# A change to a kernel

A Trainium2 kernel in raw Bass. Each change is traced through the code before it is run; then its result is given, and at the end why.

## The inputs

From the reference program:

~~~python
kernel_name = 'mk_prb_d1_jaxref_r4_88d2cc'
~~~

The reference program's inputs, by name, type and shape:

~~~text
L0_attn_x: float32 [16, 512, 256]
L0_attn_Wq: float32 [256, 256]
L0_attn_Wk: float32 [256, 256]
L0_attn_Wv: float32 [256, 256]
L0_attn_Wo: float32 [256, 256]
L0_attn_qn_w: float32 [16]
L0_attn_kn_w: float32 [16]
L0_ffn_centroids: float32 [8, 256]
L0_ffn_ln_g: float32 [256]
L0_ffn_ln_b: float32 [256]
L0_ffn_w1: float32 [8, 256, 1024]
L0_ffn_b1: float32 [8, 1024]
L0_ffn_w2: float32 [8, 1024, 256]
L0_ffn_b2: float32 [8, 256]
~~~

## The kernel

This version passes the check below. Parts that the changes do not touch are left out, as marked.

~~~python
import numpy as np
import concourse.bass as bass
from concourse import mybir
from contextlib import ExitStack
F32 = mybir.dt.float32
F32R = mybir.dt.float32r
BF16 = mybir.dt.bfloat16
I32 = mybir.dt.int32
U32 = mybir.dt.uint32
ALU = mybir.AluOpType
ACT = mybir.ActivationFunctionType
AX = mybir.AxisListType
B, N, D = 16, 512, 256
H, DH = 16, 16
E, F = 8, 1024
# ... lines 16 to 18 left out
NT = T // P
CH = N // P
KD = D // P
HU = P // DH
NFC = F // P
LN_EPS = 1e-5
RMS_EPS = float(np.finfo(np.float32).eps)
# ... lines 26 to 33 stand in the diff
        self.nc, self.name, self.ctx, self.last = nc, name, ctx, last_stage
        self.queue, self.where, self.sems, self.per = {}, {}, {}, {}
        self.first = {}
        self.apart = set()
    def sem(self, name):
        if name not in self.sems:
            self.sems[name] = self.ctx.enter_context(self.nc.semaphore(f"{self.name}_{name}"))
            self.per[name] = 0
        return name
    def op(self, eng, fn, after=(), key=None, stage=1, group=""):
        if key is not None:
            s = self.sem(f"{eng}{group}")
            self.per[s] += 1
            assert key not in self.where, key
            self.where[key] = (s, self.per[s])
        self.queue.setdefault(eng, []).append((fn, tuple(after), key, stage, group, 1))
    def dma(self, eng, fns, after=(), key=None, stage=1, group=""):
        s = self.sem("dma_" + "_".join(map(str, key)) if isinstance(key, tuple) else f"dma_{key}")
        self.per[s] += 16 * len(fns)
        self.where[key] = (s, self.per[s])
        if eng == "gpsimd":
            self.first[s] = stage - 1
        def issue(e, it):
            for f in fns:
                f(e, it).then_inc(self.sems[s], 16)
            return None
        self.queue.setdefault(eng, []).append((issue, tuple(after), key, stage, group, 16 * len(fns)))
    def value(self, step, it):
        s, k = self.where[step]
        return self.sems[s], (it - self.first.get(s, -1)) * self.per[s] + k
    def wait(self, e, after, it, apart):
# ... lines 65 to 73 left out
    def body(self, eng, e, it, stages, groups):
# ... lines 75 to 81 left out
        for fn, after, key, stage, group, n in self.queue.get(eng, []):
# ... lines 83 to 91 left out
            for a in after:
# ... lines 93 to 96 left out
                if waited.get(s, (-9, 0)) < (-back, k):
                    waited[s] = (-back, k)
                    need.append(a)
            self.wait(e, need, it, eng in ("gpsimd", "sync") or key in self.apart)
            ins = fn(e, it)
            if key is not None and ins is not None:
                ins.then_inc(self.sems[self.where[key][0]], 1)
# ... lines 104 to 118 left out
def build(nc, a, out):
    x_rows = a["x"].rearrange("b n d -> (b n) d")
    x_batch = a["x"].rearrange("b (c p) d -> b p c d", p=P)
    attn_dram = nc.dram_tensor("attn_rows", (T, D), F32, kind="Internal").ap()
    order_dram = nc.dram_tensor("order", (T, 1), I32, kind="Internal").ap()
    parts_dram = nc.dram_tensor("parts", (2, 2, 2, P, N), F32, kind="Internal").ap()
    shift_dram = nc.dram_tensor("shifts", (2, HU * CH, P), F32, kind="Internal").ap()
    with ExitStack() as top:
        def sb(name, shape, dt, ctx=top):
            return ctx.enter_context(nc.sbuf_tensor(name, shape, dt))
        k = {}
        k["ident"] = sb("ident", [P, P], F32)
        k["gain"] = sb("gain", [P, KD], F32)
        k["offset"] = sb("offset", [P, KD], F32)
        k["eps_ln"] = sb("eps_ln", [P, CH], F32)
        k["half"] = sb("half", [P, CH], F32)
        k["mean"] = sb("mean", [P, NT], F32)
        k["rstd"] = sb("rstd", [P, NT], F32)
        k["tokens"] = sb("tokens", [P, NT], I32)
        k["slot_i"] = sb("slot_i", [P, NT], I32)
        with ExitStack() as mid:
            k["scores"] = sb("scores", [P, E, NT], F32, mid)
# ... lines 141 to 168 stand in the diff
            return ctx.enter_context(nc.sbuf_tensor(name, shape, dt))
        cent = sb("cent", [P, KD, E], F32)
        xb = [sb(f"s_x{r}", [P, CH, D], F32) for r in range(2)]
        xn = [sb(f"s_xn{r}", [P, CH, D], F32) for r in range(2)]
        z = [sb(f"s_z{r}", [P, CH, D], F32) for r in range(2)]
        normT = [sb(f"s_nT{r}", [P, KD, N], F32) for r in range(2)]
        small = [[sb(f"s_{n}{r}{i}", s, F32) for n, s in
                  (("st", [P, CH, 6]), ("mv", [P, CH, 2]), ("ve", [P, CH]), ("rs", [P, CH]))]
                 for r in range(2) for i in range(2)]
        turned = [[ctx.enter_context(nc.psum_tensor(f"s_t{r}{d}", [P, N], F32)) for d in range(KD)]
                  for r in range(2)]
        score = [ctx.enter_context(nc.psum_tensor(f"s_s{r}", [P, CH, E], F32)) for r in range(2)]
        s_const, s_pool = (ctx.enter_context(nc.semaphore(n)) for n in ("s_const", "s_pool"))
        with nc.Block() as block:
            @block.sync
            def _(e):
                loads = [(k["ident"][:, :], a["ident"]), (k["gain"][:, :], a["ln_g"]),
                         (k["offset"][:, :], a["ln_b"]), (k["tokens"][:, :], a["tokens"]),
                         (cent[:, :, :], a["centroids"])]
                for dst, src in loads:
                    e.dma_start(dst, src).then_inc(s_const, 16)
                e.wait_ge(s_const, 16 * len(loads))
            @block.gpsimd
            def _(e):
# ... lines 193 to 238 stand in the diff
        for (src, _, _), land in zip(jobs, raw):
            e.dma_start(land[:, :, :], src).then_inc(sem_load, 16)
        e.wait_ge(sem_load, 16 * len(jobs))
    @block.scalar
    def _(e):
        e.preload_act_table_set("natural_log_exp_and_others")
# ... lines 245 to 248 left out
    def _(e):
        for i, ((_, hi, lo), land) in enumerate(zip(jobs, raw)):
            e.wait_ge(sem_hi, i + 1)
            e.tensor_tensor(lo[:, :, :], land[:, :, :], hi[:, :, :].bitcast(F32), ALU.subtract).then_inc(sem_lo, 1)
def attention_and_routing(nc, a, x_batch, attn_dram, order_dram, parts_dram, shift_dram, k):
    G = 4
    VW = 32
    with ExitStack() as ctx:
        def sb(name, shape, dt):
            return ctx.enter_context(nc.sbuf_tensor(name, shape, dt))
        def ps(name, shape):
            return ctx.enter_context(nc.psum_tensor(name, shape, F32))
        ctx.enter_context(nc.allow_low_precision(reason="counts of at most NT tokens are exact in bfloat16"))
# ... lines 262 to 271 left out
        xb = sb("xb", [P, CH, D], F32)
        xn = sb("xn", [P, CH, D], F32)
# ... lines 274 to 291 left out
        steps_f = sb("steps_f", [P, STEPS], F32)
# ... lines 293 to 296 left out
        zadd = sb("zadd", [P, 1], U32)
        digit = sb("digit", [P, 1], F32)
# ... lines 299 to 309 left out
        tie = sb("tie", [P, NT], F32)
        sel = sb("sel", [P, NT], BF16)
        sel_i = sb("sel_i", [P, NT], I32)
        rank2 = sb("rank2", [P, NT], F32)
        slot = sb("slot", [P, NT], F32)
        base = sb("base", [P, 1], F32)
        lowest = sb("lowest", [P, 1], F32)
        S = [ps(f"S{i}", [P, 2, N]) for i in range(2)]
# ... lines 318 to 320 left out
        sems = [ctx.enter_context(nc.semaphore(n)) for n in ("a_ld", "a_hi", "a_lo", "a_c", "a_v", "a_t", "a_p", "a_f")]
# ... lines 322 to 325 left out
        with nc.Block() as block:
            @block.sync
            def _(e):
                loads = [(wo[:, :, :], a["wo"]), (headsum[:, :], a["headsum"]), (qk_w[:, :], a["qk_w"]),
                         (cand_bits[:, :, :], a["cand_bits"]), (steps_f[:, :], a["steps_f"])]
                for dst, src in loads:
                    e.dma_start(dst, src).then_inc(s_c, 16)
                e.wait_ge(s_c, 16 * len(loads))
            @block.vector
            def _(e):
# ... lines 336 to 347 left out
                e.scalar_tensor_tensor(wq_scale[:, :], qk_w[:, 0:1], SCALE, qk_w[:, 1:2], ALU.mult, ALU.mult).then_inc(s_v, 1)
# ... lines 349 to 353 left out
            def _(e):
                e.memset(below[:, :], 1.0).then_inc(s_p, 1)
                e.wait_ge(s_p, 1)
                e.affine_select(out=below[:, :], in_=below[:, :], compare_op=ALU.is_ge, fill=0.0,
                                base=-1, pattern=[[1, P]], channel_multiplier=-1).then_inc(s_p, 1)
# ... lines 359 to 362 left out
        ph = Phase(nc, "a", ctx, 2)
        job_release = []
        def job(fill, after, key, release, stage=1):
            j = len(job_release)
            free = ("prev", job_release_tail[j % 2]) if j < 2 else job_release[j - 2]
            job_release.append(release)
# ... lines 369 to 375 stand in the diff
            ph.dma("sync", [lambda e, it: e.dma_start(xb[:, :, :], x_batch[batch(it, 0)])],
                   [("prev", ("xn",))], ("x",), 0)
        def norm_x():
            def fn(e, it):
                b = batch(it, 0)
                for c in range(CH):
                    ins = e.tensor_scalar(xn[:, c, :], xb[:, c, :], k["mean"][:, bass.ds(CH * b + c, 1)],
                                          k["rstd"][:, bass.ds(CH * b + c, 1)], ALU.subtract, ALU.mult)
                return ins
            ph.op("vector", fn, [("x",), ("prev", ("xturn", KD - 1))], ("xn",), 0)
        def turn_x(d):
            def fn(e, it, bank):
                for c in range(CH):
                    ins = e.transpose(bank[:, c * P:(c + 1) * P], xn[:, c, d * P:(d + 1) * P], k["ident"][:, :])
                return ins
            bank = job(fn, [("xn",)], ("xturn", d), ("xlo", d), 0)
            ph.op("scalar", lambda e, it: e.activation(xT[0][:, d, :], bank[:, :], ACT.Copy),
                  [("xturn", d), ("vproj", 1)], ("xhi", d), 0)
            ph.op("vector", lambda e, it: e.tensor_tensor(xT[1][:, d, :], bank[:, :], xT[0][:, d, :].bitcast(F32), ALU.subtract),
                  [("xhi", d)], ("xlo", d), 0)
# ... lines 396 to 398 left out
        def project(n, u, stage):
            def fn(e, it, bank):
                for i, (d, (pw, px)) in enumerate((d, pr) for d in range(KD) for pr in PRODUCTS):
                    ins = e.matmul(bank[:, :], w[n][pw][:, d, u * P:(u + 1) * P], xT[px][:, d, :],
                                   start=(i == 0), stop=(i == KD * len(PRODUCTS) - 1))
                return ins
            bank = job(fn, ready_x(u), (n, "proj", u), (n, "raw", u), stage)
            ph.op("vector", lambda e, it: e.tensor_copy(raw[n][:, :], bank[:, :]), [(n, "proj", u)], (n, "raw", u), stage)
            ph.op("gpsimd", lambda e, it: e.tensor_tensor(sq[n][:, :], raw[n][:, :], raw[n][:, :], ALU.mult),
                  [(n, "raw", u)], (n, "sq", u), stage)
        def rms(n, u, stage):
            bank = job(lambda e, it, bank: e.matmul(bank[:, :], headsum[:, :], sq[n][:, :], start=True, stop=True),
                       [(n, "sq", u)], (n, "ms", u), (n, "ln", u), stage)
            ph.op("scalar", lambda e, it: e.activation(inv[n][:, :], bank[:, :], ACT.Ln, bias=eps_rms[:, 0:1], scale=1.0 / DH),
                  [(n, "ms", u)], (n, "ln", u), stage)
            ph.op("scalar", lambda e, it: e.activation(inv[n][:, :], inv[n][:, :], ACT.Exp, scale=-0.5),
                  [(n, "ln", u)], (n, "inv", u), stage)
        def parts(n, u, stage):
            weight = wq_scale[:, 0:1] if n == "q" else 1.0
            ph.op("vector", lambda e, it: e.scalar_tensor_tensor(full[n][:, :], raw[n][:, :], weight, inv[n][:, :], ALU.mult, ALU.mult),
                  [(n, "inv", u), ("prev", (n, "lo", 0)) if u else (n, "lo", 1)], (n, "full", u), stage)
            out_before = ("prev", (n, "out", 0)) if u else (n, "out", 1)
            ph.op("vector", lambda e, it: e.tensor_copy(part[n][0][:, :], full[n][:, :]),
                  [(n, "full", u), out_before], (n, "hi", u), stage)
            ph.op("gpsimd", lambda e, it: e.tensor_tensor(part[n][1][:, :], full[n][:, :], part[n][0][:, :].bitcast(F32), ALU.subtract),
                  [(n, "hi", u)], (n, "lo", u), stage)
            i = "qk".index(n)
            ph.dma("sync", [lambda e, it, p=p: e.dma_start(parts_dram[u, i, p], part[n][p][:, :].bitcast(F32)) for p in range(2)],
                   [(n, "lo", u), ("prev", (n, "stack", u))], (n, "out", u), stage)
            order = (0, 0, 1) if n == "q" else (0, 1, 0)
            src = parts_dram[u, i].rearrange("s (h d) n -> s d h n", d=DH)
            last = ("qk_done", u)
            free = ("prev", last) if u == 1 or stage else last
            ph.dma("sync", [lambda e, it, r=r, p=p: e.dma_start(stack[n][u][r * DH:(r + 1) * DH, :, :].bitcast(F32), src[p])
                            for r, p in enumerate(order)],
                   [(n, "out", u), free], (n, "stack", u), stage)
        def project_v(u, stage):
            def fn(e, it, bank):
                for c in range(CH):
                    for i, (d, (px, pw)) in enumerate((d, pr) for d in range(KD) for pr in PRODUCTS):
                        ins = e.matmul(bank[:, c * P:(c + 1) * P], xT[px][:, d, c * P:(c + 1) * P],
                                       w["v"][pw][:, d, u * P:(u + 1) * P],
                                       start=(i == 0), stop=(i == KD * len(PRODUCTS) - 1))
                return ins
            bank = job(fn, ready_x(u), ("vproj", u), ("v", u), stage)
            busy = ("prev", ("pv_done", u)) if u == 1 else ("pv_done", u)
            ph.op("vector", lambda e, it: e.tensor_copy(
                v[u][:, :, :, 0:DH], bank[:, :].rearrange("p (c h d) -> p c h d", c=CH, h=HU)),
                [("vproj", u), busy], ("v", u), stage)
        s_g = {n: ctx.enter_context(nc.semaphore(f"g_{n}")) for n in ("mm", "red", "neg", "tp", "sh", "dma")}
        needed = {}
        def shift(u):
# ... lines 451 to 453 left out
            def pe(e, it):
                for i in range(pairs):
# ... lines 456 to 458 left out
                    for c in range(2):
                        ins = e.matmul(S[i % 2][:, c, :], stack["q"][u][0:3 * DH, h, (c0 + c) * P:(c0 + c + 1) * P],
                                       stack["k"][u][0:3 * DH, h, :], start=True, stop=True)
                    ins.then_inc(s_g["mm"], 1)
# ... lines 463 to 465 left out
                e.wait_ge(s_g["dma"], 64 * n_of(it) + 64)
            def dve(e, it):
# ... lines 468 to 471 left out
                e.tensor_scalar(mx[:, :], mx[:, :], -1.0, None, ALU.mult).then_inc(s_g["neg"], 1)
# ... lines 473 to 477 left out
                e.tensor_tensor(sh[1][:, :], shf[:, :], sh[0][:, :].bitcast(F32), ALU.subtract).then_inc(s_g["sh"], 1)
            def sp(e, it):
                e.wait_ge(s_g["sh"], 3 * n_of(it) + 3)
                e.nop(nofuse=True)
                for i in range(2):
                    e.dma_start(shift_dram[i], sh[i][:, :].bitcast(F32)).then_inc(s_g["dma"], 16)
                e.wait_ge(s_g["dma"], 64 * n_of(it) + 32)
                e.nop(nofuse=True)
                for i in range(2):
                    r = ROW_SHIFT + i
                    e.dma_start(stack["q"][u][r:r + 1, :, :].bitcast(F32),
                                shift_dram[i].rearrange("(o h c) q -> o h (c q)", o=1, h=HU)).then_inc(s_g["dma"], 16)
                e.wait_ge(s_g["dma"], 64 * n_of(it) + 64)
# ... lines 491 to 504 left out
        def heads(s, j):
            u, g, half = s // 4, s % 4 // 2, s % 2
            h = G * g + j
            st = [("q", "stack", u), ("k", "stack", u)]
            if u == 0:
                st = [("prev", x) for x in st]
            n = G * s + j
            free = [("exp", (n - 2) // G, (n - 2) % G)] if n >= 2 else [("prev", ("exp", 7, G - 2 + n))]
            def fn(e, it):
                for c in range(2):
                    key = 2 * half + c
                    ins = e.matmul(S[j % 2][:, c, :], stack["k"][u][:, h, key * P:(key + 1) * P],
                                   stack["q"][u][:, h, :], start=True, stop=True)
                return ins
# ... lines 519 to 524 left out
        def weigh(s, c):
            u, g, half = s // 4, s % 4 // 2, s % 2
            def fn(e, it):
                for j in range(G):
                    ins = e.matmul(pv[VW * j:VW * (j + 1), :], v[u][:, 2 * half + c, G * g + j, :],
                                   prob[s % 2][:, j, c, :], start=(half == 0 and c == 0), stop=(half == 1 and c == 1))
                return ins
# ... lines 532 to 542 left out
        def normalise(q, stage=1):
            def fn(e, it, bank):
                for c in range(CH):
                    ins = e.transpose(bank[:, c * P:(c + 1) * P], oT[q % 2][:, c * P:(c + 1) * P], k["ident"][:, :])
                return ins
            bank = job(fn, [("pvcopy", q) if stage == 1 else ("prev", ("pvcopy", q))], ("oturn", q), ("onorm", q), stage)
            seen = bank[:, :].rearrange("p (c j w) -> p c j w", c=CH, j=G)
            r = rden[q % 2]
            ph.op("vector", lambda e, it: e.reciprocal(r[:, :, :], seen[:, :, :, DH]), [("oturn", q)], ("rden", q), stage)
            free = [("o2turn", KD - 1)] if q == 0 else []
            ph.op("vector", lambda e, it: e.tensor_tensor(
                o_tok[:, :, G * DH * q:G * DH * (q + 1)].rearrange("p c (j d) -> p c j d", j=G),
                seen[:, :, :, 0:DH], r[:, :, :].unsqueeze(3).broadcast_to([P, CH, G, DH]), ALU.mult),
                [("rden", q), *free], ("onorm", q), stage)
        def turn_o(d):
            def fn(e, it, bank):
                for c in range(CH):
                    ins = e.transpose(bank[:, c * P:(c + 1) * P], o_tok[:, c, d * P:(d + 1) * P], k["ident"][:, :])
                return ins
            bank = job(fn, [("onorm", 3)], ("o2turn", d), ("o2", d), 2)
            ph.op("scalar", lambda e, it: e.activation(oT2[:, d, :], bank[:, :], ACT.Copy),
                  [("o2turn", d), ("prev", ("wo", 1))], ("o2", d), 2)
        def project_o(i):
            def fn(e, it, bank):
                for c in range(2):
                    for d in range(KD):
                        ins = e.matmul(bank[:, c * D:(c + 1) * D], oT2[:, d, (2 * i + c) * P:(2 * i + c + 1) * P],
                                       wo[:, d, :], start=(d == 0), stop=(d == KD - 1))
                return ins
            bank = job(fn, [("o2", KD - 1)], ("wo", i), ("woe", i), 2)
            ph.op("vector", lambda e, it: e.tensor_copy(ao[:, 2 * i:2 * i + 2, :], bank[:, :].rearrange("p (c d) -> p c d", c=2)),
                  [("wo", i), ("prev", ("attn",))], ("woe", i), 2)
            if i == 1:
                ph.dma("sync", [lambda e, it: e.dma_start(
                    attn_dram.rearrange("(b c p) d -> b p c d", c=CH, p=P)[it - 1], ao[:, :, :])],
# ... lines 578 to 586 stand in the diff
                  after=[before], key=("r_zc", i))
            route(lambda e, it: e.tensor_scalar(sgn[:, :], zc[:, :], 31, 1, ALU.arith_shift_right, ALU.logical_shift_right),
                  after=[("r_zc", i)], key=("r_sg", i))
            route(lambda e, it: e.tensor_tensor(thr[:, :], zc[:, :], sgn[:, :], ALU.bitwise_xor),
                  after=[("r_sg", i)], key=("r_th", i))
            route(lambda e, it: e.tensor_tensor(
                ge[:, :, :], k["scores"][:, bass.ds(it, 1), :].broadcast_to([P, CAND, NT]),
                thr[:, :].bitcast(F32).unsqueeze(2).broadcast_to([P, CAND, NT]), ALU.is_ge),
# ... lines 595 to 605 stand in the diff
        def ranks(src, after, key):
            def fn(e, it):
# ... lines 608 to 613 stand in the diff
            route(lambda e, it: e.tensor_tensor(csum[:, :], csum[:, :], cols[:, :], ALU.subtract),
                  after=[(key, "scan")], key=(key, "before"))
        def choose():
            last = STEPS - 1
            route(lambda e, it: e.tensor_scalar(sgn[:, 0:1], zcur[:, :], 31, 1, ALU.arith_shift_right, ALU.logical_shift_right),
                  after=[("r_z", last)], key=("c_sg",))
            route(lambda e, it: e.tensor_tensor(thr[:, 0:1], zcur[:, :], sgn[:, 0:1], ALU.bitwise_xor), after=[("c_sg",)], key=("c_th",))
            def flags(dst, op):
                return lambda e, it: e.tensor_tensor(dst[:, :], k["scores"][:, bass.ds(it, 1), :].rearrange("p o t -> p (o t)"),
                                                     thr[:, 0:1].bitcast(F32).broadcast_to([P, NT]), op)
# ... lines 624 to 639 stand in the diff
            route(lambda e, it: e.tensor_tensor(slot[:, :], slot[:, :], rank2[:, :], ALU.add), after=[("p_slot",)], key=("p_sum",))
            route(lambda e, it: e.tensor_scalar(base[:, :], base[:, :], float(C), None, ALU.add), key=("p_base",))
            ph.apart.add(("r_taken",))
            route(lambda e, it: e.copy_predicated(
# ... lines 644 to 685 stand in the diff
                def program(e):
                    if eng in ("tensor", "vector", "sync"):
                        needed[eng] = e.value_load(flag[0:1, 0:1], min_val=0, max_val=1)
                    for its, stages, groups in plan:
                        if isinstance(its, int):
                            ph.body(eng, e, its, stages, groups)
# ... lines 692 to 695 left out
            both, rest = {"", "route"}, {""}
# ... lines 697 to 700 left out
        s_o = [ctx.enter_context(nc.semaphore(f"o_{i}")) for i in range(2)]
        with nc.Block() as block:
            @block.vector
            def _(e):
                e.tensor_copy(k["slot_i"][:, :], slot[:, :]).then_inc(s_o[0], 1)
# ... lines 706 to 712 left out
def experts(nc, a, x_rows, attn_dram, order_dram, out, k):
    U = 2
    assert C == U * N
    with ExitStack() as ctx:
        def sb(name, shape, dt=F32):
            return ctx.enter_context(nc.sbuf_tensor(name, shape, dt))
# ... lines 719 to 727 left out
        gx = [sb(f"gx{u}", [P, CH, D]) for u in range(U)]
        ga = [sb(f"ga{u}", [P, CH, D]) for u in range(U)]
        xn = sb("e_xn", [P, CH, D])
        z = sb("e_z", [P, CH, D])
        base = [sb(f"base{u}", [P, CH, D]) for u in range(U)]
# ... lines 733 to 737 left out
        stt = [[sb(f"e_{n}{i}", s) for n, s in (("st", [P, CH, 6]), ("mv", [P, CH, 2]), ("ve", [P, CH]), ("rs", [P, CH]))]
               for i in range(2)]
        up = [ctx.enter_context(nc.psum_tensor(f"up{i}", [P, N], F32)) for i in range(2)]
        turned = [ctx.enter_context(nc.psum_tensor(f"tu{i}", [P, N], F32)) for i in range(KD)]
        down = [ctx.enter_context(nc.psum_tensor(f"dn{c}", [P, N], F32)) for c in range(CH)]
        PRODUCTS = ((0, 0), (0, 1), (1, 0))
        s_c = ctx.enter_context(nc.semaphore("e_c"))
        with nc.Block() as block:
            @block.sync
            def _(e):
# ... lines 748 to 750 left out
                for dst, src in loads:
                    e.dma_start(dst, src, allow_slow_non_contiguous=True).then_inc(s_c, 16)
                e.wait_ge(s_c, 16 * len(loads))
        ph = Phase(nc, "e", ctx, 1)
        def ex(it, stage):
            return it + 1 - stage
        def load_weights(name, raw, src):
            ph.dma("sync", [lambda e, it: e.dma_start(raw[:, :, :], src[ex(it, 0)])], [("prev", (name, "lo"))], (name, "raw"), 0)
        def split(name, raw, parts, last_use):
            ph.op("scalar", lambda e, it: e.activation(parts[0][:, :, :], raw[:, :, :], ACT.Copy),
                  [(name, "raw"), last_use], (name, "hi"), 0)
            ph.op("vector", lambda e, it: e.tensor_tensor(parts[1][:, :, :], raw[:, :, :], parts[0][:, :, :].bitcast(F32), ALU.subtract),
                  [(name, "hi")], (name, "lo"), 0)
        def gather(u):
            ph.op("gpsimd", lambda e, it: e.tensor_copy(rows_in[u][:, :], order[:, bass.ds(ex(it, 0), 1), u, :].rearrange("p o c -> p (o c)")),
                  [("rows", u) if u else ("prev", ("rows", u))], ("rows_in", u), 0)
            fns = [lambda e, it, c=c, dst=dst, src=src: e.indirect_dma_start(
                out=dst[:, c, :], out_offset=None, in_=src,
                in_offset=bass.IndirectOffsetOnAxis(ap=rows_in[u][:, c:c + 1], axis=0))
                for c in range(CH) for dst, src in ((gx[u], x_rows), (ga[u], attn_dram))]
            ph.dma("gpsimd", fns, [("rows_in", u), ("base", u) if u else ("prev", ("base", u))], ("gather", u), 0)
        def prepare(u, stage):
            tag = f"g{u}"
# ... lines 774 to 787 stand in the diff
            for d in range(KD):
                def fn(e, it, d=d):
                    for c in range(CH):
                        ins = e.transpose(turned[d][:, c * P:(c + 1) * P], z[:, c, d * P:(d + 1) * P], k["ident"][:, :])
                    return ins
                ph.op("tensor", fn, [(f"g{u}n", "out"), other("affine", 1 - u, d)], ("turn", u, d), stage)
                ph.op("vector", lambda e, it, d=d: e.tensor_scalar(nf[:, d, :], turned[d][:, :], k["gain"][:, d:d + 1],
                                                                  k["offset"][:, d:d + 1], ALU.mult, ALU.add),
                      [("turn", u, d), other("nlo", 1 - u, d)], ("affine", u, d), stage)
                ph.op("scalar", lambda e, it, d=d: e.activation(nT[u][0][:, d, :], nf[:, d, :], ACT.Copy),
                      [("affine", u, d), other("up", u, NFC - 1)], ("nhi", u, d), stage)
                ph.op("gpsimd", lambda e, it, d=d: e.tensor_tensor(nT[u][1][:, d, :], nf[:, d, :], nT[u][0][:, d, :].bitcast(F32), ALU.subtract),
                      [("nhi", u, d)], ("nlo", u, d), stage)
        def layer_up(u, fc):
# ... lines 802 to 805 left out
            def fn(e, it):
                for i, (d, (pw, px)) in enumerate((d, pr) for d in range(KD) for pr in PRODUCTS):
                    ins = e.matmul(up[fc % 2][:, :], w1[pw][:, d, fc * P:(fc + 1) * P], nT[u][px][:, d, :],
                                   start=(i == 0), stop=(i == KD * len(PRODUCTS) - 1))
                return ins
# ... lines 811 to 820 left out
        def layer_down(u, fc):
            for c in range(CH):
                def fn(e, it, c=c):
                    for i, (ph_, pw) in enumerate(PRODUCTS):
                        ins = e.matmul(down[c][:, 0:D], hid[ph_][:, fc, c * P:(c + 1) * P], w2[pw][:, fc, :],
                                       start=(fc == 0 and i == 0), stop=(fc == NFC - 1 and i == len(PRODUCTS) - 1))
                    return ins
# ... lines 828 to 847 left out
        for u in range(U):
            stage = 1 if u == 0 else 0
            for fc in range(NFC):
# ... lines 851 to 855 left out
                if fc == NFC - 3:
                    turn(1 - u, stage)
# ... lines 858 to 868 left out
                for u in range(U):
                    e.wait_ge(*ph.value(("scatter", u), E - 1))
def kernel(**inputs):
    import concourse.bacc as bacc
    from concourse.bass_utils import run_bass_kernel_spmd
    def on_partitions(w):
# ... lines 875 to 882 stand in the diff
        "wv": on_partitions(i["L0_attn_Wv"].T), "wo": on_partitions(i["L0_attn_Wo"].T),
        "qk_w": np.stack([np.tile(i["L0_attn_qn_w"], HU), np.tile(i["L0_attn_kn_w"], HU)], 1),
        "centroids": on_partitions(i["L0_ffn_centroids"].T),
        "ln_g": i["L0_ffn_ln_g"].reshape(KD, P).T, "ln_b": i["L0_ffn_ln_b"].reshape(KD, P).T,
        "w1": i["L0_ffn_w1"].reshape(E, KD, P, F).transpose(0, 2, 1, 3),
        "w2": i["L0_ffn_w2"].reshape(E, NFC, P, D).transpose(0, 2, 1, 3),
        "b1": i["L0_ffn_b1"].reshape(E, NFC, P).transpose(2, 0, 1),
        "b2": i["L0_ffn_b2"],
        "ident": np.eye(P, dtype=np.float32),
        "headsum": (row // DH == col // DH).astype(np.float32),
        "tokens": (np.arange(NT)[None, :] * P + np.arange(P)[:, None]).astype(np.int32),
        "cand_bits": np.broadcast_to(cand[None], (P, STEPS, CAND)),
        "steps_f": np.broadcast_to(np.array([2.0 ** s for s in shifts], np.float32)[None], (P, STEPS)),
# ... lines 896 to 898 left out
    for name, v in arrays.items():
# ... lines 900 to 906 left out
~~~

## The check

Each version is built for the chip and then run in the instruction-level simulator with its race detector on. The run must end, and the outputs must be finite and agree with the reference within bounds. A version can fail by a data race, a semaphore race, a deadlock, NaN or inf, wrong values, a read of memory that it has not written, or a refusal by the build. The simulator fills memory that was never written with NaN and refuses most reads of bytes that still belong to an earlier tile.

## Change 1, to the kernel above

~~~diff
--- before.py
+++ after.py
@@ -26,8 +26,8 @@
 SCALE = DH ** -0.5
 ROW_SHIFT, ROWS = 64, 96
 SAFE_BOUND = 60.0
-BITS = 2
-STEPS = 32 // BITS
+BITS = 3
+STEPS = -(-32 // BITS)
 CAND = 2 ** BITS - 1
 class Phase:
     def __init__(self, nc, name, ctx, last_stage):
@@ -141,28 +141,34 @@
             statistics_and_scores(nc, a, x_batch, k)
             attention_and_routing(nc, a, x_batch, attn_dram, order_dram, parts_dram, shift_dram, k)
         experts(nc, a, x_rows, attn_dram, order_dram, out, k)
-def layer_norm_steps(ph, tag, src, sem_src, stats, aggr, veps, rstd, k, dst, stage, free_dst=(), free_aggr=()):
-    def stat(e, it):
-        for c in range(CH):
-            ins = e.bn_stats(stats[:, c, :], src[:, c, :])
-        return ins
-    ph.op("vector", stat, sem_src, (tag, "stat"), stage)
-    def agg(e, it):
-        for c in range(CH):
-            ins = e.bn_aggr(aggr[:, c, :], stats[:, c, :])
-        return ins
-    ph.apart.add((tag, "agg"))
-    ph.op("vector", agg, [(tag, "stat"), *free_aggr], (tag, "agg"), stage)
-    ph.op("gpsimd", lambda e, it: e.tensor_tensor(veps[:, :], aggr[:, :, 1], k["eps_ln"][:, :], ALU.add),
-          [(tag, "agg")], (tag, "veps"), stage)
-    ph.op("gpsimd", lambda e, it: e.tensor_tensor(rstd[:, :], veps[:, :], k["half"][:, :], ALU.pow),
-          [(tag, "veps")], (tag, "rstd"), stage)
-    def scale(e, it):
-        for c in range(CH):
-            ins = e.tensor_scalar(dst[:, c, :], src[:, c, :], aggr[:, c, 0:1], rstd[:, c:c + 1],
-                                  ALU.subtract, ALU.mult)
-        return ins
-    ph.op("vector", scale, [(tag, "rstd"), *free_dst], (tag, "out"), stage)
+class LayerNorm:
+    def __init__(self, ph, tag, src, tiles, k, dst, stage):
+        self.ph, self.tag, self.src, self.k, self.dst, self.stage = ph, tag, src, k, dst, stage
+        self.stats, self.aggr, self.veps, self.rstd = tiles
+    def measure(self, after, free_aggr=()):
+        ph, tag, stage, k = self.ph, self.tag, self.stage, self.k
+        def stat(e, it):
+            for c in range(CH):
+                ins = e.bn_stats(self.stats[:, c, :], self.src[:, c, :])
+            return ins
+        ph.op("vector", stat, after, (tag, "stat"), stage)
+        def agg(e, it):
+            for c in range(CH):
+                ins = e.bn_aggr(self.aggr[:, c, :], self.stats[:, c, :])
+            return ins
+        ph.apart.add((tag, "agg"))
+        ph.op("vector", agg, [(tag, "stat"), *free_aggr], (tag, "agg"), stage)
+        ph.op("gpsimd", lambda e, it: e.tensor_tensor(self.veps[:, :], self.aggr[:, :, 1], k["eps_ln"][:, :], ALU.add),
+              [(tag, "agg")], (tag, "veps"), stage)
+        ph.op("gpsimd", lambda e, it: e.tensor_tensor(self.rstd[:, :], self.veps[:, :], k["half"][:, :], ALU.pow),
+              [(tag, "veps")], (tag, "rstd"), stage)
+    def scale(self, free_dst=()):
+        def fn(e, it):
+            for c in range(CH):
+                ins = e.tensor_scalar(self.dst[:, c, :], self.src[:, c, :], self.aggr[:, c, 0:1],
+                                      self.rstd[:, c:c + 1], ALU.subtract, ALU.mult)
+            return ins
+        self.ph.op("vector", fn, [(self.tag, "rstd"), *free_dst], (self.tag, "out"), self.stage)
 def statistics_and_scores(nc, a, x_batch, k):
     with ExitStack() as ctx:
         def sb(name, shape, dt):
@@ -193,46 +199,54 @@
                 e.memset(k["eps_ln"][:, :], LN_EPS)
                 e.memset(k["half"][:, :], -0.5).then_inc(s_pool, 1)
                 e.wait_ge(s_pool, 1)
-        ph = Phase(nc, "s", ctx, 1)
-        for r in range(2):
-            def b(it, ahead=0, r=r):
-                return 2 * (it + ahead) + r
-            st, mv, ve, rs = small[2 * r]
-            st2, mv2, ve2, rs2 = small[2 * r + 1]
-            n1, n2 = f"a{r}", f"b{r}"
-            layer_norm_steps(ph, n1, xb[r], [("prev", ("x", r))], st, mv, ve, rs, k, xn[r], 1,
-                             free_aggr=[("prev", (n1, "kept"))])
-            ph.dma("sync", [lambda e, it, r=r, b=b: e.dma_start(xb[r][:, :, :], x_batch[b(it, 1)])],
-                   [(n1, "out")], ("x", r), 0)
-            def keep(e, it, rs=rs, mv=mv, b=b):
-                e.tensor_copy(k["rstd"][:, bass.ds(CH * b(it), CH)], rs[:, :])
-                return e.tensor_copy(k["mean"][:, bass.ds(CH * b(it), CH)], mv[:, :, 0])
-            ph.op("gpsimd", keep, [(n1, "rstd")], (n1, "kept"))
-            layer_norm_steps(ph, n2, xn[r], [(n1, "out")], st2, mv2, ve2, rs2, k, z[r], 1,
-                             [("prev", ("turn", r, KD - 1))])
+        ph = Phase(nc, "s", ctx, 2)
+        R2 = range(2)
+        def first(it, r, stage):
+            return CH * (2 * (it + 1 - stage) + r)
+        norm = [[LayerNorm(ph, f"a{r}", xb[r], small[2 * r], k, xn[r], 0),
+                 LayerNorm(ph, f"b{r}", xn[r], small[2 * r + 1], k, z[r], 1)] for r in R2]
+        for r in R2:
+            ph.dma("sync", [lambda e, it, r=r: e.dma_start(xb[r][:, :, :], x_batch[2 * (it + 1) + r])],
+                   [("prev", (f"a{r}", "out"))], ("x", r), 0)
+        for r in R2:
             for d in range(KD):
                 def turn(e, it, r=r, d=d):
                     for c in range(CH):
                         ins = e.transpose(turned[r][d][:, c * P:(c + 1) * P],
                                           z[r][:, c, d * P:(d + 1) * P], k["ident"][:, :])
                     return ins
-                ph.op("tensor", turn, [(n2, "out"), ("prev", ("gain", r, d))], ("turn", r, d))
+                ph.op("tensor", turn, [("prev", (f"b{r}", "out")), ("prev", ("gain", r, d))], ("turn", r, d), 2)
                 ph.op("scalar", lambda e, it, r=r, d=d: e.activation(
                     normT[r][:, d, :], turned[r][d][:, :], ACT.Identity, bias=k["offset"][:, d:d + 1],
-                    scale=k["gain"][:, d:d + 1]), [("turn", r, d), ("prev", ("score", r))], ("gain", r, d))
+                    scale=k["gain"][:, d:d + 1]), [("turn", r, d), ("prev", ("score", r))], ("gain", r, d), 2)
+        for r in R2:
             def score_mm(e, it, r=r):
                 for c in range(CH):
                     for d in range(KD):
                         ins = e.matmul(score[r][:, c, :], normT[r][:, d, c * P:(c + 1) * P],
                                        cent[:, d, :], start=(d == 0), stop=(d == KD - 1))
                 return ins
-            ph.op("tensor", score_mm, [("gain", r, KD - 1), ("prev", ("keep", r))], ("score", r))
-            ph.op("vector", lambda e, it, r=r, b=b: e.tensor_copy(
-                k["scores"][:, :, bass.ds(CH * b(it), CH)].rearrange("p e c -> p c e"), score[r][:, :, :]),
-                [("score", r)], ("keep", r))
+            ph.op("tensor", score_mm, [("gain", r, KD - 1), ("prev", ("keep", r))], ("score", r), 2)
+        for r in R2:
+            norm[r][1].measure([("prev", (f"a{r}", "out"))])
+        for r in R2:
+            norm[r][0].measure([("x", r)], [("prev", (f"kept{r}",))])
+        for r in R2:
+            norm[r][1].scale([("turn", r, KD - 1)])
+        for r in R2:
+            norm[r][0].scale([(f"b{r}", "out")])
+            def keep(e, it, r=r):
+                at = bass.ds(first(it, r, 0), CH)
+                e.tensor_copy(k["rstd"][:, at], norm[r][0].rstd[:, :])
+                return e.tensor_copy(k["mean"][:, at], norm[r][0].aggr[:, :, 0])
+            ph.op("gpsimd", keep, [(f"a{r}", "rstd")], (f"kept{r}",), 0)
+        for r in R2:
+            ph.op("vector", lambda e, it, r=r: e.tensor_copy(
+                k["scores"][:, :, bass.ds(first(it, r, 2), CH)].rearrange("p e c -> p c e"), score[r][:, :, :]),
+                [("score", r)], ("keep", r), 2)
         n = B // 2
         run_phase(nc, ph, ["sync", "vector", "gpsimd", "tensor", "scalar"],
-                  [(-1, {0}, {""}), ((0, n - 1), {0, 1}, {""}), (n - 1, {1}, {""})])
+                  [(-1, {0}, {""}), (0, {0, 1}, {""}), ((1, n - 1), {0, 1, 2}, {""}), (n - 1, {1, 2}, {""}), (n, {2}, {""})])
 def split_weights(nc, ctx, block, jobs, raw, sem_load, sem_hi, sem_lo):
     @block.sync
     def _(e):
@@ -369,7 +383,7 @@
             bank = W[j % 2]
             ph.op("tensor", lambda e, it: fill(e, it, bank), [*after, free], key, stage)
             return bank
-        job_release_tail = [("onorm", 1), ("onorm", 2)]
+        job_release_tail = [("v", 0), ("onorm", 2)]
         def batch(it, stage):
             return it + 1 - stage
         def load_x():
@@ -578,9 +592,8 @@
                     [("woe", 0), ("woe", 1)], ("attn",), 2)
         def route(fn, eng="vector", after=(), key=None):
             ph.op(eng, fn, after, key, 1, "route")
-        def bits_step(i):
+        def bits_ask(i):
             before = ("r_z", i - 1) if i else ("r_init",)
-            shift_f = steps_f[:, i:i + 1]
             if i == 0:
                 route(lambda e, it: e.memset(zcur[:, :], -2 ** 31), after=[("prev", ("r_taken",))], key=("r_init",))
             route(lambda e, it: e.tensor_tensor(zc[:, :], zcur[:, :].broadcast_to([P, CAND]), cand_bits[:, i, :], ALU.bitwise_xor),
@@ -595,11 +608,12 @@
                 after=[("r_th", i)], key=("r_ge", i))
             route(lambda e, it: e.tensor_reduce(part_cnt[:, :], ge[:, :, :], AX.X, ALU.add),
                   after=[("r_ge", i)], key=("r_pc", i))
+        def bits_answer(i):
             route(lambda e, it: e.matmul(R[:, 0:CAND], ones_h[:, :], part_cnt[:, :], start=True, stop=True),
                   "tensor", [("r_pc", i)], ("r_cnt", i))
             route(lambda e, it: e.tensor_scalar(gem[:, :], R[:, 0:CAND], float(C), None, ALU.is_ge, ALU.add, accum_out=digit[:, :]),
                   after=[("r_cnt", i)], key=("r_dg", i))
-            route(lambda e, it: e.tensor_scalar(zadd[:, :], digit[:, :], shift_f, None, ALU.mult),
+            route(lambda e, it: e.tensor_scalar(zadd[:, :], digit[:, :], steps_f[:, i:i + 1], None, ALU.mult),
                   after=[("r_dg", i)], key=("r_za", i))
             route(lambda e, it: e.tensor_tensor(zcur[:, :], zcur[:, :], zadd[:, :].bitcast(I32), ALU.bitwise_xor),
                   after=[("r_za", i)], key=("r_z", i))
@@ -608,6 +622,7 @@
                 e.matmul(R[:, NT:2 * NT], below[:, :], src[:, :], start=True, stop=True)
                 return e.matmul(R[:, 2 * NT:3 * NT], ones_h[:, :], src[:, :], start=True, stop=True)
             route(fn, "tensor", after, (key, "mm"))
+        def rank_rows(key):
             route(lambda e, it: e.tensor_copy(cols[:, :], R[:, 2 * NT:3 * NT]), after=[(key, "mm")], key=(key, "col"))
             route(lambda e, it: e.tensor_tensor_scan(csum[:, :], cols[:, :], zero[:, :], 0.0, ALU.add, ALU.add),
                   after=[(key, "col")], key=(key, "scan"))
@@ -624,16 +639,20 @@
             route(flags(gt, ALU.is_gt), after=[("c_th",)], key=("c_gt",))
             route(flags(eq, ALU.is_equal), key=("c_eq",))
             route(lambda e, it: e.tensor_reduce(gt_cnt[:, :], gt[:, :], AX.X, ALU.add), after=[("c_gt",)], key=("c_gc",))
+        def missing():
             route(lambda e, it: e.matmul(R[:, 0:1], ones_h[:, :], gt_cnt[:, :], start=True, stop=True), "tensor", [("c_gc",)], ("c_gn",))
             route(lambda e, it: e.tensor_scalar(need[:, :], R[:, 0:1], -1.0, float(C), ALU.mult, ALU.add), after=[("c_gn",)], key=("c_need",))
+        def ties():
             ranks(eq, [("c_eq",), ("c_need",)], "tie")
+        def choose_ties():
+            rank_rows("tie")
             route(lambda e, it: e.tensor_tensor(rank[:, :], R[:, NT:2 * NT], csum[:, :], ALU.add), after=[("tie", "before")], key=("c_rank",))
             route(lambda e, it: e.scalar_tensor_tensor(tie[:, :], rank[:, :], need[:, 0:1], eq[:, :], ALU.is_lt, ALU.mult),
                   after=[("c_rank",)], key=("c_tie",))
             route(lambda e, it: e.tensor_tensor(sel[:, :], gt[:, :], tie[:, :], ALU.add), after=[("c_tie",)], key=("c_sel",))
             route(lambda e, it: e.tensor_copy(sel_i[:, :], sel[:, :]), after=[("c_sel",)], key=("c_seli",))
         def place():
-            ranks(sel, [("c_sel",)], "slot")
+            rank_rows("slot")
             route(lambda e, it: e.tensor_tensor(rank2[:, :], R[:, NT:2 * NT], csum[:, :], ALU.add), after=[("slot", "before")], key=("p_rank",))
             route(lambda e, it: e.scalar_tensor_tensor(rank2[:, :], rank2[:, :], base[:, 0:1], sel[:, :], ALU.add, ALU.mult),
                   after=[("p_rank",)], key=("p_slot",))
@@ -644,42 +663,39 @@
                 k["scores"][:, :, :], sel_i[:, :].unsqueeze(1).broadcast_to([P, E, NT]),
                 lowest[:, :].unsqueeze(1).broadcast_to([P, E, NT])),
                 after=[("p_base",)], key=("r_taken",))
-        def unit_ops(u, stage, at):
-            return {at: [lambda: project("q", u, stage)],
-                    at + 1: [lambda: project("k", u, stage), ],
-                    at + 2: [lambda: rms("q", u, stage), lambda: project_v(u, stage)],
-                    at + 3: [lambda: parts("q", u, stage), lambda: rms("k", u, stage)],
-                    at + 4: [lambda: parts("k", u, stage)]}
-        extra = {i: [] for i in range(17)}
-        extra[0].append(lambda: normalise(3, 2))
-        for at, fns in unit_ops(1, 1, 1).items():
-            extra[at] += fns
-        extra[4] += [load_x]
-        extra[5] += [norm_x]
-        extra[6] += [lambda: turn_x(0), lambda: turn_x(1), lambda: normalise(0)]
-        extra[3].insert(0, lambda: turn_o(0))
-        extra[3].insert(1, lambda: turn_o(1))
-        extra[5].append(lambda: project_o(0))
-        extra[6].append(lambda: project_o(1))
-        for at, fns in unit_ops(0, 0, 8).items():
-            extra[at] += fns
-        extra[11].append(lambda: normalise(1))
-        extra[14].append(lambda: normalise(2))
+        def unit(u, stage, at):
+            return [(at, lambda: project("q", u, stage)), (at + 1, lambda: project("k", u, stage)),
+                    (at + 2, lambda: rms("q", u, stage)), (at + 3, lambda: rms("k", u, stage)),
+                    (at + 4, lambda: parts("q", u, stage)), (at + 4, lambda: project_v(u, stage)),
+                    (at + 5, lambda: parts("k", u, stage))]
+        work = unit(1, 1, 0) + unit(0, 0, 8) + [
+            (1, lambda: normalise(3, 2)), (3, lambda: turn_o(0)), (4, lambda: turn_o(1)),
+            (5, lambda: project_o(0)), (6, lambda: project_o(1)),
+            (4, load_x), (5, norm_x), (6, lambda: turn_x(0)), (7, lambda: turn_x(1)),
+            (7, lambda: normalise(0)), (11, lambda: normalise(1)), (15, lambda: normalise(2))]
+        ask = {i: (lambda i=i: bits_ask(i)) for i in range(STEPS)}
+        answer = {i: (lambda i=i: bits_answer(i)) for i in range(STEPS)}
+        ask[STEPS], answer[STEPS] = choose, missing
+        answer[STEPS + 1] = ties
+        ask[STEPS + 2] = choose_ties
+        answer[STEPS + 2] = lambda: ranks(sel, [("c_sel",)], "slot")
+        ask[STEPS + 3] = place
         for s in range(8):
             if s % 4 == 0:
                 shift(s // 4)
             for half in range(2):
+                point = 2 * s + half
+                ask.get(point, lambda: None)()
                 heads(s, 2 * half)
                 heads(s, 2 * half + 1)
                 if s:
                     weigh(s - 1, half)
-                for fn in extra[2 * s + half]:
-                    fn()
-                bits_step(2 * s + half)
-        choose()
+                for at, fn in work:
+                    if at == point:
+                        fn()
+                answer.get(point, lambda: None)()
         weigh(7, 0)
         weigh(7, 1)
-        place()
         assert len(job_release) % 2 == 0 and job_release[-2:] == job_release_tail, job_release
         with nc.Block() as block:
             def program_for(eng):
@@ -774,14 +790,18 @@
             gathered = ("prev", ("gather", 1)) if u else ("gather", 0)
             def other(*step):
                 return ("prev", step) if u else step
-            layer_norm_steps(ph, tag, gx[u], [gathered], *stt[0], k, xn, stage, [other("base", 1 - u)])
+            one = LayerNorm(ph, tag, gx[u], stt[0], k, xn, stage)
+            one.measure([gathered])
+            one.scale([other("base", 1 - u)])
             ph.op("gpsimd", lambda e, it: e.tensor_copy(rows[u][:, :], rows_in[u][:, :]),
                   [gathered, other("scatter", u)], ("rows", u), stage)
             ph.op("vector", lambda e, it: e.tensor_tensor(ga[u][:, :, :], ga[u][:, :, :], gx[u][:, :, :], ALU.add),
                   [gathered], ("xa", u), stage)
             ph.op("vector", lambda e, it: e.tensor_tensor(base[u][:, :, :], ga[u][:, :, :], xn[:, :, :], ALU.add),
                   [("xa", u), (tag, "out"), other("y", u, CH - 1)], ("base", u), stage)
-            layer_norm_steps(ph, tag + "n", xn, [(tag, "out")], *stt[1], k, z, stage, [other("turn", 1 - u, KD - 1)])
+            two = LayerNorm(ph, tag + "n", xn, stt[1], k, z, stage)
+            two.measure([(tag, "out")])
+            two.scale([other("turn", 1 - u, KD - 1)])
         def turn(u, stage):
             def other(*step):
                 return ("prev", step) if u else step
@@ -875,8 +895,10 @@
         return w.reshape(-1, P, w.shape[-1]).transpose(1, 0, 2)
     i = {n: np.asarray(v) for n, v in inputs.items()}
     row, col = np.arange(P)[:, None], np.arange(P)[None, :]
-    shifts = [32 - BITS * (s + 1) for s in range(STEPS)]
-    cand = np.array([[(c + 1) << s for c in range(CAND)] for s in shifts], np.uint32).view(np.int32)
+    shifts = [BITS * s for s in range(STEPS)][::-1]
+    beyond = 0xff7fffff
+    cand = np.array([[(c + 1) << s if (c + 1) << s < 2 ** 32 else beyond for c in range(CAND)] for s in shifts],
+                    np.uint32).view(np.int32)
     arrays = {
         "x": i["L0_attn_x"],
         "wq": on_partitions(i["L0_attn_Wq"].T), "wk": on_partitions(i["L0_attn_Wk"].T),
~~~

### Trace

1. Hunks in order.
- H1: `BITS` 3, so `STEPS` = 11 and `CAND` = 7. This resizes `steps_f`, `cand_bits`, `zc`, `ge` and `R[:, 0:CAND]`.
- H2: `layer_norm_steps` becomes `LayerNorm.measure` and `.scale`, with the same keys.
- H3: the statistics phase gets three stages, a new op order and a new plan. It touches `xb`, `xn`, `z`, `small`, `turned`, `score`, `k["mean"]`, `k["rstd"]` and `k["scores"]`.
- H4: `job_release_tail` becomes `[("v",0),("onorm",2)]`, for banks `W[0]` and `W[1]`.
- H5–H8: routing is split into ask and answer parts over PSUM `R`.
- H9: a new schedule over points 0..15.
- H10: the experts phase uses the class.
- H11: the host `shifts` and `cand`.

2. H1 and H11, values. `shifts` = 30, 27, ..., 0. At s=30, c+1 = 1..3 fits in 32 bits, and c+1 = 4..7 gives `beyond`.
- `zcur` = 0x80000000, so `zc` = 0x7f7fffff, `sgn` = 0, and `thr` is the largest finite float. No score reaches it, so `digit` ≤ 3.
- `zadd` ≤ 3·2^30 fits U32. Later digits are 7·2^s at most and are exact in fp32. The bit fields 31:30, 29:27, ..., 2:0 are disjoint.
- Can a candidate be a NaN pattern? After digit 1 at step 0, `zcur` = 0xC0000000 and `thr` covers small negatives. After digit 3, candidates reach 0x78000000, which is finite.
- After digit 0, `zcur` = 0x80000000 and the first candidate 0x88000000 maps to 0xF7FFFFFF, which is finite. A NaN needs the threshold near ±FLT_MAX, which counts of at least C exclude.

3. H3 indices, n = 8.
- Stage 0 runs at it = -1..6, with `x_batch[2*(it+1)+r]` = 0..15 and `first(it,r,0)` = 0..60.
- Stage 1 runs at it = 0..7.
- Stage 2 runs at it = 1..8, with `first(it,r,2)` = 4·(2(it−1)+r) = 0..60, below NT = 64.
- How `body` skips inactive stages and drops waits on steps that never ran is in omitted lines. `last_stage` = 2 is passed, the plan's highest stage.

4. H3 vector order within one trip: b-measure, a-measure, b-scale, a-scale, keep.
- `xb`: the DMA waits on prev `a out`, which is the last reader. The stats precede it by the chain stat→agg→veps→rstd→out.
- `xn`: the a-scale writes after `(b, out)` of this trip. That op is the last reader and follows b-stat by the same chain. The b-measure reads after prev `a out`.
- `z`: the b-scale waits on `("turn", r, KD-1)` of this trip, which read the `z` written in the previous trip. Matmuls complete in program order according to the Trainium skill, "TensorE: Matmul & The Clock Gate", so d=0 is covered too.
- There is no cycle, because `turn` needs only prev steps. `score` needs `gain` and prev `keep`.

5. H3 small tiles. Is a-`aggr` overwritten while it is still read?
- Its gpsimd reader `keep` is closed by prev `kept`. Its vector reader, prev `a out`, is closed through the DMA, since a-stat waits on `("x", r)` and that DMA waited on prev `a out`.
- For b-`aggr` and b-`rstd`, b-stat waits on prev `a out`, which waited on that trip's `b out`.
- At it=0 these tiles are first written, so nothing earlier reads them.
- The a-`rstd` rewrite follows agg, which follows prev `kept`.
- The `mean` copy reads `aggr` after `rstd`, which follows agg.
- `turned`, `normT` and `score` keep their prev `gain`, `score` and `keep` waits.

6. H9 job order, j = 0..19:
- p0 Pq1; p1 Pk1, N3; p2 Rq1; p3 Rk1, To0; p4 Pv1, To1
- p5 Po0; p6 Po1, Tx0; p7 Tx1, N0
- p8 Pq0; p9 Pk0; p10 Rq0; p11 Rk0, N1; p12 Pv0; p15 N2

The count is 20, which is even. The last two releases are `("v",0)` and `("onorm",2)`, so the assert matches H4. Each `free` names the release of job j−2, which is queued earlier on its own engine.

7. Forward references, looking for cycles.
- `xhi` at p6 waits on `("vproj",1)` from p4, which is earlier.
- `onorm 0` at p7 waits on `o2turn 1` from p4.
- To0 at p3 waits on `onorm 3` from p1.
- `normalise(0)` at p7 needs `pvcopy 0`. `weigh(1,1)` is issued at p5, which is earlier.
- `("v",0)` at p12 needs `pv_done 0`. `weigh(3,1)` is at p9.
- The u=0 stacks at p12 and p13 need `qk_done 0`, and the heads for s=3 end at p7.
- The u=1 stacks come from `parts` at p4 and p5, before `shift(1)` and the heads at p8.
- `v[1]` at p4 precedes `weigh(4,·)` at p10.
- `oT[0]` is read by N0 at p7 and refilled after `weigh(5,1)` at p13. `oT[1]` is read by N3 at p1 and N1 at p11. The `pvcopy` waits are in omitted lines.

8. `raw`, `sq` and `inv` have no explicit free waits. Does bank chaining cover them?
- `raw q` for u=0 (p8, vector) overwrites what `full q1` (p4, vector) read. It waits on job 13, whose free is `("xlo",1)`, a later vector op than `full q1` on the same counting semaphore.
- `raw k` for u=0 waits on job 14, whose free is `onorm 0`, which is later than `full k1` at p5.
- Next trip, `raw q1` waits on job 0, whose free is prev `("v",0)`. That op is queued after `parts("q")` at p12, so `full q0` is covered.
- `raw k1` waits on job 1, whose free is prev `onorm 2` at p15, after `full k0` at p13.
- `sq` and `inv` are written downstream of `raw`. Their old readers (the `ms` matmul, the in-place `Exp` and `full`) are upstream of the same frees.
- `xT` is rewritten at p6 and p7 after `vproj 1`, the last PE reader. The u=0 readers of the previous trip finish earlier on PE.
- `xlo` follows `xhi`, so bank reads by the two engines do not overlap.

9. H5–H8, routing. The points used run to STEPS+3 = 14, within 0..15, so `place` is issued.
- The order is p11 choose/missing, p12 ties, p13 choose_ties/ranks(sel), p14 place.
- Each cross-engine wait names an op queued earlier.
- Can PE write `R` while vector reads it? `r_cnt i` follows `r_pc i`, which follows `r_z i−1` and `r_dg i−1`.
- `c_gn` follows `c_gc`, which follows `r_z 10`. The tie matmul waits on `c_need`.
- The slot matmul waits on `c_sel`, which follows `c_rank`.
- The next trip's first matmul follows `r_init`, which waits on prev `r_taken`.
- Width: CAND = 7 is below NT, and `R[:, 0:7]` fp32 fits. The `part_cnt` shape is in omitted lines, and its bf16 counts of at most 64 are exact.
- Splitting the functions leaves the relative route order on vector unchanged. `r_taken` is still the last route op.

10. H10 issues the same ops with the same waits as before. Space: `ge` grows from 3·64 to 7·64 elements per partition, which is small.

11. Weighing. No printed line gives an unordered access, a cycle or an out-of-range index. The riskiest new access is the `raw q1` write of the next trip against `full q0`. It is closed by `job_release_tail[0] = ("v", 0)` together with the parts-before-project_v order. The residual risk lies in the omitted wait logic under the five-entry plan and in the omitted `pvcopy` and `shift` waits. The forecast is a pass.

Verdict before the run: it passes the check (chance of passing: 66 in 100).

### Result

The version passed the check.

## Why change 1 passed

A near version failed with a data race:

~~~text
RaceCondition: Single-core race (core 0)
WRITE(s_xn0) without proper synchronization with prior op READ(s_xn0) which is DVE instruction #57, but this WRITE is only synchronized with DVE instructions through #52.
Prior Instruction I-199 : DVE TensorScalarPtr wait:S[s_tensor]>=8 out=[dt.float32@s_z0_set:[[1024, 128], [1, 256]]] in=[dt.float32@s_xn0_set:[[1024, 128], [1, 256]], dt.float32@s_mv01_set:[[8, 128], [1, 1]], dt.float32@s_rs01_set:[[4, 128], [1, 1]]] op0=AluOpType.subtract reverse0=False op1=AluOpType.mult reverse1=False apply_transpose=False is_tensor_scalar_addr=False is_scalar_tensor_tensor=False is_tensor_tensor_scan=False negate_second_output=False 
[cut]
~~~

From that version to this one:

~~~diff
--- before.py
+++ after.py
@@ -235,5 +235,5 @@
             norm[r][1].scale([("turn", r, KD - 1)])
         for r in R2:
-            norm[r][0].scale()
+            norm[r][0].scale([(f"b{r}", "out")])
             def keep(e, it, r=r):
                 at = bass.ds(first(it, r, 0), CH)
~~~

The change pipelines the statistics phase, so `xn[r]` now has a reader and a writer of different batches in one trip. `norm[r][1].scale` reads `xn[r]`, which holds the previous batch, into `z[r]`. Then `norm[r][0].scale` overwrites `xn[r]`. Both run on VectorE. The wait `norm[r][0].scale([(f"b{r}", "out")])` orders them.

The near version calls `norm[r][0].scale()`, which waits only on `(tag, "rstd")`. The message names the reader: I-199, out `s_z0`, in `s_xn0`, `s_mv01`, `s_rs01`, the scale of `norm[0][1]`. The writer's instruction is cut off, but the message names a write of `s_xn0`, and in the printed code only the scale of `norm[0][0]` writes that tile.

The counts fit trip 0. Trip −1 issues 24 DVE instructions and the four measures of trip 0 issue 32, so #57 is the first b-scale instruction. #52 ends the `bn_stats` of `norm[1][0]`, which the following `bn_aggr` waited on. `s_tensor>=8` is 6 per trip plus 2, for `("turn", 0, 1)`.

The rule comes from the message: a VectorE write needs a wait or an explicit drain that covers an earlier VectorE read of the same bytes. The Trainium skill, "VectorE: DVE Perf Modes", measures stale data for a same-engine read after a write and does not cover a write after a read. The near version's effect on a chip is not run.

The trace in hindsight. Step 4 decided it: the a-scale writes `xn` after `(b, out)` of the same trip, the wait that the near version lacks. Step 11 named the `raw q1` write as the riskiest access, while the near run failed on `xn`. Steps 3 and 7 rested on left-out lines: stage skipping in `body`, and the `pvcopy` and `qk_done` waits. Step 6 took `shift` to add no job, and step 9 took `part_cnt` as bf16 from unprinted lines. The pass settles these doubts for the simulator only.

To carry over. When a change moves the reader and the writer of one SBUF buffer into different pipeline stages, check that the overwrite waits on the last read of that trip, even when both are VectorE instructions.
